# A change to a kernel

A Trainium2 kernel in Tile for eight cores. Each change is traced through the code before it is run; then its result is given, and at the end why.

## The inputs

From the reference program:

~~~python
kernel_name = 'mk_adaln_d1_jaxref_r8_7e01bd'
~~~

The reference program's inputs, by name, type and shape, before any split over the cores:

~~~text
L0_attn_x: bfloat16 [16, 256, 256]
L0_attn_w_qkv: bfloat16 [768, 256]
L0_attn_b_qkv: bfloat16 [768]
L0_attn_w_o: bfloat16 [256, 256]
L0_attn_b_o: bfloat16 [256]
L0_ffn_router_w: bfloat16 [8, 256]
L0_ffn_gate_w: bfloat16 [8, 512, 256]
L0_ffn_up_w: bfloat16 [8, 512, 256]
L0_ffn_down_w: bfloat16 [8, 256, 512]
L0_c: bfloat16 [16, 256]
L0_wmod: bfloat16 [256, 1536]
~~~

## The kernel

This version passes the check below. Parts that the changes do not touch are left out, as marked.

~~~python
from concourse import mybir
from concourse.kernels.custom_comms.operand import get_peer_info
from concourse.libnrt import PhysicalAddress
from concourse.replica_groups import logical_to_physical_core_id
from concourse.masks import make_identity, make_upper_triangular
BF = mybir.dt.bfloat16
F32 = mybir.dt.float32
I32 = mybir.dt.int32
EN = mybir.EngineType
ACT = mybir.ActivationFunctionType
ALU = mybir.AluOpType
X = mybir.AxisListType.X
P = 128
E = 8
def input_shard_spec():
    rows = ("core_a", "core_b", "hbm")
    return {"L0_attn_x": (rows, None, None), "L0_c": (rows, None)}
def kernel(tc, ins, outs):
    nc = tc.nc
    V, S, G, T, SY = nc.vector, nc.scalar, nc.gpsimd, nc.tensor, nc.sync
    x, c = ins["L0_attn_x"], ins["L0_c"]
    wqkv, bqkv = ins["L0_attn_w_qkv"], ins["L0_attn_b_qkv"]
# ... lines 23 to 31 left out
    ):
        def ps(tag, dt=F32):
            return pp.tile([P, 512 if dt == F32 else 1024], dt, name=f"ps{tag}" + ("" if dt == F32 else "h"), tag=tag, bufs={"A": 4, "B": 2, "C": 2}[tag])
        x_sb = cp.tile([P, 4, 256], BF, name="x_sb")
        xv = x[:, :, :].rearrange("b (n p) d -> p (b n) d", p=P)
        SY.dma_start(out=x_sb[:, 0:2, :], in_=xv[:, 0:2, :])
        cT = cp.tile([P, 2, 2], BF, name="cT")
        S.dma_start(out=cT[:].rearrange("p b k -> p (b k)"), in_=c[:, :].rearrange("b (k p) -> p (b k)", p=P), allow_slow_non_contiguous=True)
        wm = [cp.tile([P, 2, 512], BF, name=f"wm{i}") for i in range(3)]
        wmv = wmod[:, :].rearrange("(k p) m -> p k m", p=P)
        S.dma_start(out=wm[0][:], in_=wmv[:, :, 0:512])
        SY.dma_start(out=x_sb[:, 2:4, :], in_=xv[:, 2:4, :])
        S.preload_act_table(ACT.Silu)
        wT = cp.tile([P, 2, 768], BF, name="wT")
        SY.dma_start_transpose(out=wT[:], in_=wqkv[:, :])
        rows = cp.tile([8, P], BF, name="rows")
        G.dma_start(out=rows[0:6, :], in_=bqkv[:].rearrange("(n p) -> n p", p=P))
        G.dma_start(out=rows[6:8, :], in_=bo[:].rearrange("(n p) -> n p", p=P))
        rw_n = cp.tile([8, 256], BF, name="rw_n")
        SY.dma_start(out=rw_n[:], in_=rw[:, :])
        wo_n = cp.tile([P, 2, 256], BF, name="wo_n")
# ... lines 53 to 56 left out
        for e in range(E):
            for lst, nm, src, shp in ((gT, "g", gw, [P, 2, 512]), (uT, "u", uw, [P, 2, 512]), (dT, "d", dw, [P, 4, 256])):
                t = cp.tile(shp, BF, name=f"{nm}T{e}")
                SY.dma_start_transpose(out=t[:], in_=src[e])
                lst.append(t)
        dz = cp.tile([P, 512], BF, name="dz")
        V.memset(dz[:], 0.0)
        def warm(dst, n):
            for _ in range(n):
                T.matmul(dst, lhsT=dz[:, 0:P], rhs=dz[:, 0 : dst.free_size()], start=True, stop=True, skip_group_check=True)
        pz = ps("B")
        warm(pz[:], 7)
        mhalf = cp.tile([P, 4], F32, name="mhalf")
        V.memset(mhalf[:], -0.5)
        ident = cp.tile([P, P], BF, name="ident")
        make_identity(nc, ident[:])
        upper = cp.tile([P, P], BF, name="upper")
        make_upper_triangular(nc, upper[:])
        slot = cp.tile([P, 1], F32, name="slot")
        sl32 = cp.tile([P, 1], I32, name="sl32")
        G.iota(sl32[:], [[1, 1]], base=1, channel_multiplier=1)
        io32 = cp.tile([P, P], I32, name="io32")
        G.iota(io32[:], [[1, P]], base=1, channel_multiplier=0)
        vp = [cp.tile([P, 2, 16, 17], BF, name=f"vp{b}") for b in range(2)]
        for b in range(2):
            V.memset(vp[b][:, :, :, 16:17], 1.0)
        onesq = cp.tile([P, P], BF, name="onesq")
        iota1 = cp.tile([P, P], BF, name="iota1")
        tri = cp.tile([P, 8, 8], F32, name="tri")
        half = cp.tile([P, 2], F32, name="half")
        iv = ident[:].rearrange("p (j n r) -> p n j r", n=2, r=16)
        V.memset(tri[:], 0.0)
        mone = cp.tile([P, 1], F32, name="mone")
        V.memset(mone[:], -1.0)
        V.memset(onesq[:], 1.0)
        eps = cp.tile([P, 1], F32, name="eps")
        V.memset(eps[:], 1e-5)
        hm = cp.tile([P, 2, 4], F32, name="hm")
        def half_masks():
            for n in range(2):
                V.tensor_reduce(hm[:, n, :], iv[:, n], X, ALU.add)
            V.tensor_reduce(half[:], hm[:], X, ALU.add)
        for e in range(1, 8):
            V.memset(tri[:, e, 0:e], 1e-30)
        scf = cp.tile([P, 2, 2], F32, name="scf")
        sch = cp.tile([P, 2, 2], BF, name="sch")
        scl = cp.tile([P, 2, 2], BF, name="scl")
# ... lines 104 to 106 left out
        def mod_part(i, tag):
            pm = ps(tag)
            for m in range(4):
                for n, (k, sc) in enumerate(parts):
                    T.matmul(pm[:, 2 * m : 2 * m + 2], lhsT=wm[i][:, k, 128 * m : 128 * m + 128], rhs=sc[:, :, k], start=n == 0, stop=n == 3)
            return pm
        def mod_copy(i, pm):
            md = cp.tile([P, 2, 2, 2], F32, name=f"mod{i}")
            V.tensor_copy(md[:], pm[:, 0:8].rearrange("p (w k b) -> p w k b", w=2, k=2))
            return md[:, 0], md[:, 1]
        c1 = cp.tile([P, 2, 2], F32, name="c1")
        gab = cp.tile([P, 2, 2, 2], F32, name="gab")
        gaa = cp.tile([P, 2, 2, 2], F32, name="gaa")
        gas = cp.tile([P, 2, 2, 2], F32, name="gas")
        ga = gab[:, 0]
        bcol = cp.tile([P, 4, 2, 2], F32, name="bcol")
        brow = cp.tile([16, P], F32, name="brow")
        bdram = nc.dram_tensor("brow_dram", [16 * P], F32)
        ident32 = cp.tile([P, P], F32, name="ident32")
        bc = cp.tile([P, 4, 2, 256], F32, name="bc")
        def mod_rest(mod1, mod2):
            (ga_r, sb), (cb, gb_r) = mod1, mod2
            for i, src in enumerate((ga_r, gb_r)):
                V.scalar_tensor_tensor(gaa[:, i], src, -1.0, src, ALU.mult, ALU.max)
                V.tensor_scalar(gas[:, i], src, 0.0, 2.0, ALU.is_ge, ALU.mult)
            V.tensor_scalar(gaa[:], gaa[:], 0.25, None, ALU.max)
            V.scalar_tensor_tensor(gab[:], gas[:], -1.0, gaa[:], ALU.add, ALU.mult)
        def mod_cols(mod1, mod2):
            sb, cb = mod1[1], mod2[0]
            dst = [bcol[:, n].rearrange("p b k -> p k b") for n in range(4)]
            V.tensor_scalar(dst[0], cb, 1.0, None, ALU.add)
            V.tensor_copy(dst[1], sb)
            mod_rest(mod1, mod2)
            V.tensor_copy(dst[2], gab[:, 1])
            V.reciprocal(dst[3], gab[:, 1])
        def mod_rows():
            pr = ps("C")
            T.transpose(pr[0:16, 0:P], bcol[:].rearrange("p n b k -> p (n b k)"), ident32[:])
            V.tensor_copy(brow[:], pr[0:16, 0:P])
            scale_wo(0)
            G.dma_start(out=bdram[:].rearrange("(r p) -> r p", p=P), in_=brow[:])
            scale_wo(1)
            G.dma_start(out=bc[:].rearrange("p n b d -> p (n b d)"), in_=bdram[:].partition_broadcast(P))
        cols = cp.tile([P, 8], BF, name="cols")
        kb = cp.tile([P, 2], F32, name="kb")
        qb = cp.tile([P, 2], F32, name="qb")
        bog = cp.tile([P, 2, 2], BF, name="bog")
        rT = cp.tile([P, 2, 8], BF, name="rT")
        woT = [cp.tile([P, 2, 256], BF, name=f"woT{b}") for b in range(2)]
        def bias_columns():
            pt = ps("C", BF)
            T.transpose(pt[:, 0:8], rows[:], ident[0:8, 0:8])
            V.tensor_copy(cols[:], pt[:, 0:8])
            V.tensor_copy(qb[:], cols[:, 0:2])
            V.tensor_copy(kb[:], cols[:, 2:4])
        wogs = [cp.tile([P, 2, 256], BF, name=f"wog{b}") for b in range(2)]
        def scale_wo(b):
            for k in range(2):
                G.tensor_scalar(wogs[b][:, k, :], wo_n[:, k, :], ga[:, k, b : b + 1], None, ALU.mult)
        def out_weights_a(b):
            wog = wogs[b]
            pt = ps("C", BF)
            for t in range(2):
                for k in range(2):
                    T.transpose(pt[:, 256 * t + 128 * k : 256 * t + 128 * k + 128], wog[:, k, 128 * t : 128 * t + 128], ident[:])
            V.tensor_copy(woT[b][:], pt[:, 0:512].rearrange("p (t e) -> p t e", t=2))
        def out_weights_b():
            pb = ps("C")
# ... lines 175 to 178 left out
            bg = wp.tile([P, 2, 2], F32, name="bg")
            V.tensor_tensor(bg[:], ga, cols[:, 6:8].unsqueeze(2).to_broadcast([P, 2, 2]), ALU.mult)
            V.tensor_tensor(bog[:], bg[:], pb[:, 0:4].rearrange("p (m b) -> p m b", m=2), ALU.add)
            pr = ps("C", BF)
# ... lines 183 to 185 left out
        def rstd(mv, n, nm):
            rs = wp.tile([P, n], F32, name=f"rs{nm}")
            V.tensor_scalar(rs[:], mv[:, :, 1], 1e-5, None, ALU.add)
            G.tensor_tensor(rs[:], rs[:], mhalf[:, 0:n], ALU.pow)
            return rs
        hT = cp.tile([P, 2, 2, 256], BF, name="hT")
        mv1 = cp.tile([P, 4, 2], F32, name="mv1")
        hn1 = [cp.tile([P, 2, 256], BF, name=f"hn1{b}") for b in range(2)]
        rs1 = cp.tile([P, 4], F32, name="rs1")
        def norm1(b):
            st = wp.tile([P, 2, 6], F32, name="st1")
            two = slice(2 * b, 2 * b + 2)
            for i in range(2):
                V.bn_stats(st[:, i, :], x_sb[:, 2 * b + i, :])
            for i in range(2):
                V.bn_aggr(mv1[:, 2 * b + i, :], st[:, i, :])
            V.tensor_scalar(rs1[:, two], mv1[:, two, 1], 1e-5, None, ALU.add)
            G.tensor_tensor(rs1[:, two], rs1[:, two], mhalf[:, 0:2], ALU.pow)
        def center1(n):
            V.tensor_scalar(hn1[n // 2][:, n % 2, :], x_sb[:, n, :], mv1[:, n, 0:1], rs1[:, n : n + 1], ALU.subtract, ALU.mult)
        def modulate1(b):
            pts = [ps("C", BF) for k in range(2)]
            for k, pt in enumerate(pts):
                for i in range(2):
                    T.transpose(pt[:, 128 * i : 128 * i + 128], hn1[b][:, i, 128 * k : 128 * k + 128], ident[:])
            for k, pt in enumerate(pts):
                if b == 0 and k == 0:
                    S.activation(hT[:, k, b, :], pt[:, 0:256], ACT.Identity, bias=sa[:, k, b : b + 1], scale=c1[:, k, b : b + 1])
                else:
                    V.tensor_scalar(hT[:, k, b, :], pt[:, 0:256], c1[:, k, b : b + 1], sa[:, k, b : b + 1], ALU.mult, ALU.add)
        qT = cp.tile([P, 2, 2, 2, 256], BF, name="qT")
        kT = cp.tile([P, 2, 2, 256], BF, name="kT")
        def proj_qk(t, b, tags):
            pk = ps(tags[0])
            pq = ps(tags[1]) if len(tags) > 1 else pk
            o = 0 if len(tags) > 1 else 256
            for w, dst in ((1, pk[:, 0:256]), (0, pq[:, o : o + 256])):
                for k in range(2):
                    T.matmul(dst, lhsT=wT[:, k, 256 * w + 128 * t : 256 * w + 128 * t + 128], rhs=hT[:, k, b, :], start=k == 0, stop=k == 1)
            if len(tags) > 1:
                S.activation(kT[:, t, b, :], pk[:, 0:256], ACT.Identity, bias=kb[:, t : t + 1])
            else:
                V.tensor_scalar(kT[:, t, b, :], pk[:, 0:256], kb[:, t : t + 1], None, ALU.add)
            for n in range(2):
                V.tensor_scalar(qT[:, n, t, b, :], pq[:, o : o + 256], qb[:, t : t + 1], half[:, n : n + 1], ALU.add, ALU.mult)
        def proj_v(b):
            pv = ps("C")
            for i in range(2):
                for k in range(2):
                    T.matmul(pv[:, 256 * i : 256 * i + 256], lhsT=hT[:, k, b, 128 * i : 128 * i + 128], rhs=wT[:, k, 512:768], start=k == 0, stop=k == 1)
            V.tensor_copy(vp[b][:, :, :, 0:16], pv[:].rearrange("p (i h r) -> p i h r", i=2, r=16))
        class Group:
            pass
        order = [8 * t + 4 * jj + 2 * j + n for t in range(2) for jj in range(2) for n in range(2) for j in range(2)]
        def scores(G_):
            G_.p = {}
            for o in range(0, 16, 2):
                heads = order[o : o + 2]
                scs = [ps("A") for h in heads]
                for kt in range(2):
                    for h, sc in zip(heads, scs):
                        t, j, n = h // 8, h % 8 // 2, h % 2
                        r = slice(32 * j, 32 * j + 32)
                        T.matmul(sc[:, 256 * kt : 256 * kt + 256], lhsT=kT[r, t, G_.g, 128 * kt : 128 * kt + 128], rhs=qT[r, n, t, G_.g, :], start=True, stop=True)
                for h, sc in zip(heads, scs):
                    G_.p[h] = wp.tile([P, 2, 2, P], BF, name="pT", tag=f"pT{h}", bufs=1)
                    S.activation(G_.p[h][:], sc[:].rearrange("p (k i q) -> p k i q", i=2, k=2), ACT.Exp, scale=0.25)
                yield
        def weigh(G_):
            G_.po = [ps("B") for b in range(2)]
            yield
            for o in range(0, 16, 2):
                for h in order[o : o + 2]:
                    for i in range(2):
                        for kt in range(2):
                            T.matmul(G_.po[i][:, 17 * h : 17 * h + 17], lhsT=G_.p[h][:, kt, i, :], rhs=vp[G_.g][:, kt, h, :], start=kt == 0, stop=kt == 1, skip_group_check=True)
                yield
        def chain(G_, slow=False):
# ... lines 264 to 267 left out
            def inputs(tag, last):
                po = ps(tag)
                for i in range(2):
                    T.matmul(po[:, 256 * i : 256 * i + 256], lhsT=ident[:], rhs=x_sb[:, 2 * g + i, :], start=i == 0, stop=False, skip_group_check=True)
                for i in range(2):
                    for k in range(2):
                        o = 256 * i + 128 * k
                        T.matmul(po[:, o : o + 128], lhsT=bog[:, k, g : g + 1].to_broadcast([P, P]), rhs=ident[:], start=False, stop=last, skip_group_check=True)
                return po
            def flip(dst, src):
                pt = ps("C", BF)
                ptv = pt[:, 0:512].rearrange("p (k q) -> p k q", k=2)
                for i in range(2):
                    for k in range(2):
                        T.transpose(ptv[:, k, 128 * i : 128 * i + 128], src(i, k), ident[:])
                evac(dst[:], ptv)
            G_.x1 = cp.tile([P, 2, 256], F32, name=f"x1{sfx}")
            po = inputs("C", not ahead)
            if not ahead:
                S.copy(G_.x1[:], po[:].rearrange("p (i d) -> p i d", i=2))
            yield
            on = wp.tile([P, 2, 16, 16], BF, name="on")
            G_.rc = cp.tile([P, 2, 16], F32, name=f"rc{sfx}")
            povs = [po[:, 0:272].rearrange("p (h r) -> p h r", r=17) for po in G_.po]
            for b, pov in enumerate(povs):
                V.reciprocal(G_.rc[:, b, :], pov[:, :, 16])
            for b, pov in enumerate(povs):
                V.tensor_tensor(on[:, b], pov[:, :, 0:16], G_.rc[:, b, :].unsqueeze(2).to_broadcast([P, 16, 16]), ALU.mult)
            yield
            oT = wp.tile([P, 2, 256], BF, name="oT")
            flip(oT, lambda i, k: on[:, i, 8 * k : 8 * k + 8, :])
            yield
            if not ahead:
                po = ps("B")
            for i in range(2):
                for k in range(2):
                    T.matmul(po[:, 256 * i : 256 * i + 256], lhsT=oT[:, k, 128 * i : 128 * i + 128], rhs=woT[g][:, k, :], start=not ahead and i == 0 and k == 0, stop=k == 1, skip_group_check=True)
            x1 = po[:].rearrange("p (i d) -> p i d", i=2)
            yield
            st = wp.tile([P, 2, 6], F32, name="st")
            mv = wp.tile([P, 2, 2], F32, name="mv")
            if not ahead:
                V.tensor_tensor(G_.x1[:], G_.x1[:], x1, ALU.add)
                x1 = G_.x1[:]
            for i in range(2):
                V.bn_stats(st[:, i, :], x1[:, i, :])
            for i in range(2):
                V.bn_aggr(mv[:, i, :], st[:, i, :])
            rs = rstd(mv, 2, "f")
            G_.x1_copy = lambda: S.copy(G_.x1[:], x1)
            if slow:
                G_.x1_copy()
            hc = wp.tile([P, 2, 256], F32, name="hc")
            h2 = cp.tile([P, 2, 256], BF, name=f"h2{sfx}")
            def center():
                for i in range(2):
                    V.scalar_tensor_tensor(hc[:, i, :], x1[:, i, :], mv[:, i, 0:1], c1b[:, g, :], ALU.subtract, ALU.mult)
            if ahead:
                center()
            yield
            if not ahead:
                center()
            for i in range(2):
                V.scalar_tensor_tensor(h2[:, i, :], hc[:, i, :], rs[:, i : i + 1], sbb[:, g, :], ALU.mult, ALU.add)
            yield
            G_.h2T = h2T = wp.tile([P, 2, 256], BF, name="h2T")
            flip(h2T, lambda i, k: h2[:, i, 128 * k : 128 * k + 128])
            yield
            pl = ps("C")
            for i in range(2):
                for k in range(2):
                    T.matmul(pl[:, 8 * i : 8 * i + 8], lhsT=h2T[:, k, 128 * i : 128 * i + 128], rhs=rT[:, k, :], start=k == 0, stop=k == 1)
            lg = pl[:, 0:16].rearrange("p (i e) -> p i e", i=2)
            yield
            mx = wp.tile([P, 2], F32, name="mx")
            pe = wp.tile([P, 2, 8], F32, name="pe")
            z = wp.tile([P, 2], F32, name="z")
            z9 = wp.tile([P, 2], F32, name="z9")
            q = wp.tile([P, 2, 8, 8], F32, name="cmpq")
            sx = wp.tile([P, 2, 8], F32, name="sx")
            mask = cp.tile([P, 2, 8], BF, name=f"mask{sfx}")
            w = cp.tile([P, 2, 8], F32, name=f"w{sfx}")
            sl = wp.tile([P, 2, 8], F32, name="sl")
# ... lines 351 to 353 left out
            si = wp.tile([P, 2, 8], F32, name="si")
# ... lines 355 to 374 left out
            pc = ps("C")
# ... lines 376 to 378 left out
                warm(ps("A")[:, 0:256], 4)
            V.reciprocal(z[:], z[:])
            G_.pw = cp.tile([P, 2, 8, 2], F32, name=f"pw{g}")
# ... lines 382 to 384 left out
            sel = wp.tile([P, 2, E, P], BF, name="sel")
            G_.hg = cp.tile([P, 2, E, P], BF, name=f"hg{g}")
            yield
            def select(e2, eng=V, n=2):
                for i in range(2):
                    for e in range(e2, e2 + n):
                        eng.tensor_scalar(sel[:, i, e, :], iota1[:], G_.pos[:, i, e : e + 1], None, ALU.is_equal)
            def gather(e2, evac, n=2):
                pg = ps("C")
                m = 128 * n
                for k in range(2):
                    for i in range(2):
                        T.matmul(pg[:, m * k : m * k + m], lhsT=h2[:, i, 128 * k : 128 * k + 128], rhs=sel[:, i, e2 : e2 + n, :], start=i == 0, stop=i == 1)
                evac(G_.hg[:, :, e2 : e2 + n, :], pg[:, 0 : 2 * m].rearrange("p (k e s) -> p k e s", k=2, e=n))
# ... lines 399 to 419 left out
        def spread(G_):
            G_.selT = cp.tile([P, E, 2, P], BF, name=f"selT{G_.g}")
            pt = ps("C")
            T.transpose(pt[0:32, 0:P], G_.pw[:].rearrange("p n e i -> p (n e i)"), ident32[:])
            row = wp.tile([32, P], BF, name="pwrow")
            S.copy(row[:], pt[0:32, 0:P])
            dram = nc.dram_tensor(f"pw_dram{G_.g}", [2, 16 * P], BF)
            SY.dma_start(out=dram[:, :].rearrange("n (r p) -> (n r) p", p=P), in_=row[:])
            wide = cp.tile([P, 2, E, 2, P], BF, name=f"pww{G_.g}")
            wv = wide[:].rearrange("p n e i q -> p n (e i q)")
            for o in range(0, 16 * P, 8 * P):
                for n in range(2):
                    SY.dma_start(out=wv[:, n, o : o + 8 * P], in_=dram[n, o : o + 8 * P].partition_broadcast(P))
            yield
            for o in range(0, E, 2):
                V.scalar_tensor_tensor(G_.selT[:, o : o + 2], wide[:, 0, o : o + 2], slot[:], wide[:, 1, o : o + 2], ALU.is_equal, ALU.mult)
                yield
        def ffn(gs):
            todo = [(G_, e) for G_ in gs for e in range(E)]
            hs, ys = {}, {}
            def up(n):
                G_, e = todo[n]
                pgu = []
                for wt in (gT[e], uT[e]):
                    pg = ps("A")
                    for m in range(4):
                        for k in range(2):
                            T.matmul(pg[:, 128 * m : 128 * m + 128], lhsT=wt[:, k, 128 * m : 128 * m + 128], rhs=G_.hg[:, k, e, :], start=k == 0, stop=k == 1)
                    pgu.append(pg)
                return pgu
            def glu(n, pgu):
                sg = wp.tile([P, 512], BF, name="sg", bufs=3)
                hs[n] = wp.tile([P, 512], BF, name="hh", bufs=3)
                S.activation(sg[:], pgu[0][:], ACT.Silu)
                V.tensor_tensor(hs[n][:], sg[:], pgu[1][:], ALU.mult)
            def down(n):
                G_, e = todo[n]
                po = ps("A")
                for m in range(4):
                    T.matmul(po[:, 0:256], lhsT=hs[n][:, 128 * m : 128 * m + 128], rhs=dT[e][:, m, :], start=m == 0, stop=m == 3)
                ys[n] = wp.tile([P, 256], BF, name="y", bufs=8)
                S.copy(ys[n][:], po[:, 0:256])
            def scatter(n):
                G_, e = todo[n]
                if e == 0 and not G_.g:
                    G_.acc = ps("B")
                for i in range(2):
                    T.matmul(G_.acc[:, 256 * i : 256 * i + 256], lhsT=G_.selT[:, e, i, :], rhs=ys[n][:], start=e == 0 and i == 0 and not G_.g, stop=e == E - 1, skip_group_check=True)
                if e == E - 1:
                    G_.out = [cp.tile([P, 256], BF, name=f"mine{G_.g}{i}") for i in range(2)]
                    fo = wp.tile([P, 2, 256], F32, name="fo")
                    accv = G_.acc[:].rearrange("p (i d) -> p i d", i=2)
                    for i in range(2):
                        if G_.g:
                            V.tensor_tensor(G_.out[i][:], accv[:, i], gbb[:, G_.g], ALU.mult)
                        else:
                            V.tensor_tensor(fo[:, i], accv[:, i], gbb[:, G_.g], ALU.mult)
                            V.tensor_tensor(G_.out[i][:], fo[:, i], G_.x1[:, i], ALU.add)
            def scatters():
                for n in range(len(todo)):
                    scatter(n)
                    yield
            def experts():
                for n in range(len(todo) + 1):
                    if n < len(todo):
                        pgu = up(n)
                    yield
                    if n < len(todo):
                        glu(n, pgu)
                    yield
                    if n >= 1:
                        down(n - 1)
                    yield
            return experts(), scatters()
        flag = cp.tile([1, 16], F32, name="flag")
        flags = cp.tile([1, 8, 16], F32, name="flags")
        low = cp.tile([1, 1], F32, name="low")
        lowi = cp.tile([1, 1], I32, name="lowi")
        def guard(G_):
            ok = wp.tile([P, 2, 16], F32, name="ok")
            mn = wp.tile([P, 2], F32, name="mn")
            mb = wp.tile([P, 1], BF, name="mb")
            V.tensor_scalar(ok[:], G_.rc[:], 1e30, None, ALU.is_le)
            V.scalar_tensor_tensor(ok[:], G_.rc[:], 1e-30, ok[:], ALU.is_ge, ALU.mult)
            V.tensor_reduce(mn[:, 0:1], ok[:].rearrange("p i h -> p (i h)"), X, ALU.min)
            V.tensor_reduce(mn[:, 1:2], G_.pw[:, 0].rearrange("p e i -> p (e i)"), X, ALU.max)
            V.scalar_tensor_tensor(mb[:], mn[:, 1:2], 128.0, mn[:, 0:1], ALU.is_le, ALU.mult)
            yield
            pf = ps("C")
            T.matmul(pf[0:1, 0:1], lhsT=mb[:], rhs=onesq[:, 0:1], start=True, stop=True)
            V.tensor_copy(flag[:, 8 * G_.g : 8 * G_.g + 8], pf[0:1, 0:1].to_broadcast([1, 8]))
            yield
        def share():
            with tc.collective(replica_groups=[list(range(8))], shared_outs=[flags[:]], sems=1) as cc:
                (recv,) = cc.sems
                inc = cc.remote_dma_broadcast_einops(flags[:], flag[:], remote_sem=recv, repeat="R p f -> S p R f")
                cc.wait_inc(recv, inc, acquire=[flags[:]])
            yield
        def decide(gs):
            V.tensor_reduce(low[:], flags[:].rearrange("p r f -> p (r f)"), X, ALU.min)
            V.tensor_copy(lowi[:], low[:])
            v = nc.values_load(lowi[:], engines=[EN.PE, EN.Activation, EN.DVE, EN.Pool], min_val=0, max_val=128, skip_runtime_bounds_check_because="only compared with a constant")
            with tc.If(v < 128):
                for G_ in gs:
                    safe(G_)
                    send_again(G_)
        def safe(G_):
            F_ = Group()
            g = F_.g = G_.g
            F_.po = [ps("A") for b in range(2)]
            S.preload_act_table(ACT.Exp)
            for i in range(2):
                for h in range(16):
                    t, j, n = h // 8, h % 8 // 2, h % 2
                    r = slice(32 * j, 32 * j + 32)
                    sc = ps("A")
                    T.matmul(sc[:, 0:256], lhsT=qT[r, n, t, g, 128 * i : 128 * i + 128], rhs=kT[r, t, g, :], start=True, stop=True)
                    mx = wp.tile([P, 1], F32, name="smx")
                    V.tensor_reduce(mx[:], sc[:, 0:256], X, ALU.max)
                    V.tensor_scalar(mx[:], mx[:], -0.25, None, ALU.mult)
                    p_ = wp.tile([P, 256], BF, name="sp")
                    S.activation(p_[:], sc[:, 0:256], ACT.Exp, scale=0.25, bias=mx[:])
                    pt = ps("C", BF)
                    for kt in range(2):
                        T.transpose(pt[:, 128 * kt : 128 * kt + 128], p_[:, 128 * kt : 128 * kt + 128], ident[:])
                    pT = wp.tile([P, 256], BF, name="spT")
                    V.tensor_copy(pT[:], pt[:, 0:256])
                    for kt in range(2):
                        T.matmul(F_.po[i][:, 17 * h : 17 * h + 17], lhsT=pT[:, 128 * kt : 128 * kt + 128], rhs=vp[g][:, kt, h, :], start=kt == 0, stop=kt == 1, skip_group_check=True)
            ch = chain(F_, slow=True)
            for _ in range(10):
                next(ch)
            V.reciprocal(F_.z[:], F_.z[:])
            V.tensor_tensor(F_.w[:], F_.pe[:], F_.z[:].unsqueeze(2).to_broadcast([P, 2, 8]), ALU.mult)
            V.tensor_tensor(F_.w[:], F_.w[:], F_.mask[:], ALU.mult)
            acc = wp.tile([P, 2, 256], F32, name="fo")
            for e in range(E):
                hh = wp.tile([P, 4, 256], BF, name="shh", tag="hc")
                for m in range(4):
                    pg = ps("A")
                    for n, wt in enumerate((gT[e], uT[e])):
                        for k in range(2):
                            T.matmul(pg[:, 256 * n : 256 * n + 256], lhsT=wt[:, k, 128 * m : 128 * m + 128], rhs=F_.h2T[:, k, :], start=k == 0, stop=k == 1)
                    sg = wp.tile([P, 256], BF, name="ssg")
                    S.activation(sg[:], pg[:, 0:256], ACT.Silu)
                    V.tensor_tensor(hh[:, m, :], sg[:], pg[:, 256:512], ALU.mult)
                for i in range(2):
                    py = ps("A")
# ... lines 568 to 571 left out
                    else:
                        V.scalar_tensor_tensor(acc[:, i], py[:, 0:256], F_.w[:, i, e : e + 1], acc[:, i], ALU.mult, ALU.add)
            for i in range(2):
                V.tensor_tensor(acc[:, i], acc[:, i], gbb[:, g], ALU.mult)
                V.tensor_tensor(G_.out[i][:], acc[:, i], F_.x1[:, i], ALU.add)
        ov = out[:, :, :].rearrange("(r b) (i p) d -> b p r i d", r=8, p=P)
        def to_rank(arm, r, dst):
            base = arm.logical - arm.logical % 8
            src, to = (PhysicalAddress.from_phys(logical_to_physical_core_id(base + n), node_id=arm.node_id_4) for n in (r, dst))
            return get_peer_info(src, to)
        def send(G_):
            g = G_.g
            with tc.collective(replica_groups=[list(range(8))], shared_outs=[e[:] for e in G_.every], sems=2, alternate_barrier_sems=True) as cc:
                for arm in tc.SwitchCoreId(engines=[EN.Pool], n=128):
                    rank = arm.logical % 8
                    for i, every in enumerate(G_.every):
                        to = to_rank(arm, rank, 0)
                        cc.remote_dma(every[:, rank, :], G_.out[i][:], remote_sem=cc.sems[i], pid=to.peer_pid, routing_id=to.peer_routing_id, dma_engine_mask=to.peer_dma_mask)
                    if rank == 0:
                        inc = sum(to_rank(arm, r, 0).peer_dma_mask.bit_count() for r in range(8))
                        for i, every in enumerate(G_.every):
                            cc.wait_inc(cc.sems[i], inc, acquire=[every[:]])
            for i, every in enumerate(G_.every):
                eng = (SY, SY) if g == 0 else (SY, S)
                for h in range(2):
                    eng[h].dma_start(out=ov[g, :, 4 * h : 4 * h + 4, i], in_=every[:, 4 * h : 4 * h + 4, :])
            yield
        def send_again(G_):
            for i, every in enumerate(G_.every):
                with tc.collective(replica_groups=[list(range(8))], shared_outs=[every[:]], sems=1) as cc:
                    (recv,) = cc.sems
                    inc = cc.remote_dma_broadcast_einops(every[:], G_.out[i][:], remote_sem=recv, repeat="R p f -> S p R f")
                    cc.wait_inc(recv, inc, acquire=[every[:]])
                G.dma_start(out=ov[G_.g, :, :, i], in_=every[:])
        def consts():
            V.tensor_copy(iota1[:], io32[:])
            V.tensor_copy(slot[:], sl32[:])
        def weave(plan, **gens):
            done = dict.fromkeys(gens, -1)
            for word in plan.split():
                name, _, n = word.partition(".")
                for _ in range(int(n) - done[name] if n else 1):
                    next(gens[name])
                    done[name] += 1
        groups = [Group(), Group()]
        for g, G_ in enumerate(groups):
            G_.g = g
        norm1(0)
        V.tensor_copy(sch[:], scf[:])
        V.tensor_tensor(scl[:], scf[:], sch[:], ALU.subtract)
        half_masks()
        V.tensor_copy(ident32[:], ident[:])
        warm(pz[:, 0:256], 4)
        pm0 = mod_part(0, "A")
        for n in range(2):
# ... lines 627 to 634 left out
        def setup():
            proj_qk(1, 0, "B")
            yield
            norm1(1)
            for n in range(2, 4):
                center1(n)
            yield
            pm1, pm2 = mod_part(1, "C"), mod_part(2, "C")
            mod1, mod2 = mod_copy(1, pm1), mod_copy(2, pm2)
            mod_cols(mod1, mod2)
            yield
            mod_rows()
            yield
            proj_v(0)
            yield
            modulate1(1)
            yield
            proj_qk(0, 1, "C")
            yield
            proj_qk(1, 1, "C")
            yield
            proj_v(1)
            yield
            out_weights_a(0)
            yield
            out_weights_a(1)
            yield
            out_weights_b()
            consts()
            for G_ in groups:
                G_.every = [cp.tile([P, 8, 256], BF, name=f"every{G_.g}{i}") for i in range(2)]
                for every in G_.every:
                    G.memset(every[:], 0.0)
            yield
        def residual(G_):
            xg = wp.tile([P, 2, 256], F32, name="xg", tag="fo")
            parts_ = [wp.tile([P, 2, 256], BF, name=f"xg{n}", tag=f"pT{n}", bufs=1) for n in range(2)]
            G.tensor_tensor(xg[:], G_.x1[:], igb[:, G_.g].unsqueeze(1).to_broadcast([P, 2, 256]), ALU.mult)
            yield
            S.copy(parts_[0][:], xg[:])
            G.tensor_tensor(parts_[1][:], xg[:], parts_[0][:], ALU.subtract)
            yield
            G_.acc = ps("B")
            for n, xp in enumerate(parts_):
                T.matmul(G_.acc[:], lhsT=ident[:], rhs=xp[:].rearrange("p i d -> p (i d)"), start=n == 0, stop=False, skip_group_check=True)
            yield
        def load_silu():
            S.preload_act_table(ACT.Silu)
            yield
        def copy_x1(G_):
            G_.x1_copy()
            yield
        def keep_warm(dst):
            while True:
                warm(dst() if callable(dst) else dst, 1)
                yield
        experts, scatters = ffn(groups)
        c1b, sbb, gbb, igb = (bc[:, n] for n in range(4))
        weave(
            "A0.0 S.0 u u A0.1 S.1 u u A0.2 S.2 u A0.3 S.3 u S.4 A0.4 S.5 W0.0 w w S.6 A0.5 W0.2 w S.7 S.8 A0.6 W0.4 w S.9 S.10 A0.7 "
            "S.11 W0.5 w A1.0 K0.0 W0.7 W0.8 K0.1 W1.0 A1.1 A1.2 v v v K0.2 v A1.3 K0.3 v v W1.1 K1.0 A1.4 v W1.2 v v v K0.5 A1.5 "
            "W1.3 v v K0.6 C0 A1.6 v v W1.4 K0.7 v W1.5 K0.8 A1.7 L0 v v v v W1.6 v v v W1.7 W1.8 K0.11 B0.0 K0.13 F.0 K1.1 F.1 K0.14 "
            "K1.2 F.3 F.4 K1.3 F.5 K1.4 F.7 Q.0 K1.5 F.8 F.10 B0.2 K0.15 Q.1 F.11 K1.6 F.13 K1.8 K0.16 F.14 K1.9 F.16 F.17 F.18 K1.10 "
            "R.1 Q.2 F.19 F.20 K1.11 B0.4 F.22 B1.0 K1.12 F.23 R.3 K1.13 F.25 X.0 Y.0 K1.14 F.26 R.5 F.28 B1.2 F.29 R.6 F.31 X.1 Y.1 "
            "Z B1.4 F.32 R.7 O0 "
            "K1.15 F.34 F.35 R.8 K1.16 F.37 F.38 R.9 F.40 F.41 R.11 F.43 F.44 R.12 F.46 F.47 R.13 F.49 F.50 R.15 O1 ",
            A0=scores(groups[0]), A1=scores(groups[1]), W0=weigh(groups[0]), W1=weigh(groups[1]),
            K0=chain(groups[0]), K1=chain(groups[1]), F=experts, R=scatters, S=setup(), L0=load_silu(), C0=copy_x1(groups[0]), X=guard(groups[0]), Y=guard(groups[1]), Z=share(), O0=send(groups[0]), O1=send(groups[1]), B0=spread(groups[0]), B1=spread(groups[1]), Q=residual(groups[1]), u=keep_warm(pz[:, 0:240]), w=keep_warm(lambda: groups[0].po[1][:, 272:512]), v=keep_warm(lambda: groups[1].po[0][:, 272:512]),
        )
        decide(groups)
~~~

## The check

Each version is built for the chip and then run in the instruction-level simulator with its race detector on. The run must end, and the outputs must be finite and agree with the reference within bounds. A version can fail by a data race, a semaphore race, a deadlock, NaN or inf, wrong values, a read of memory that it has not written, or a refusal by the build. The simulator fills memory that was never written with NaN and refuses most reads of bytes that still belong to an earlier tile. Tile gives a tile its slot at its first write; tiles of one tag take their slots in the order in which the code first writes them, while other ready work may be reordered; a deadlock over slots is found when the kernel is built. The race detector takes semaphore waits and drains, with what follows from them, as order. Queue order serves between TensorE's matmuls and transposes, except in the row-tile case below; on another engine it does not order a compute instruction's write after an earlier compute instruction's read, whatever the distance. It also counts as data races, when nothing orders them, two engines on one PSUM bank and 32-partition quadrant, reads included; two matmuls from different row tiles of one tiling mode into one bank and quadrant; and two Pool instructions in which different Q7 cores both read or both write the same 16 partitions, the cores being counted from each operand's start partition. A wait on an engine's compute instruction covers its earlier compute instructions. Most reads of SBUF or PSUM bytes last written under another tensor's name are refused, padding included.

## Change 1, to the kernel above

~~~diff
--- before.py
+++ after.py
@@ -239,26 +239,29 @@
         order = [8 * t + 4 * jj + 2 * j + n for t in range(2) for jj in range(2) for n in range(2) for j in range(2)]
         def scores(G_):
             G_.p = {}
-            for o in range(0, 16, 2):
-                heads = order[o : o + 2]
-                scs = [ps("A") for h in heads]
+            for a in range(8):
+                b, heads = a // 4, order[4 * (a % 4) : 4 * (a % 4) + 4]
+                scs = [ps("A") for j in range(2)]
                 for kt in range(2):
-                    for h, sc in zip(heads, scs):
+                    for m, h in enumerate(heads):
                         t, j, n = h // 8, h % 8 // 2, h % 2
                         r = slice(32 * j, 32 * j + 32)
-                        T.matmul(sc[:, 256 * kt : 256 * kt + 256], lhsT=kT[r, t, G_.g, 128 * kt : 128 * kt + 128], rhs=qT[r, n, t, G_.g, :], start=True, stop=True)
-                for h, sc in zip(heads, scs):
-                    G_.p[h] = wp.tile([P, 2, 2, P], BF, name="pT", tag=f"pT{h}", bufs=1)
-                    S.activation(G_.p[h][:], sc[:].rearrange("p (k i q) -> p k i q", i=2, k=2), ACT.Exp, scale=0.25)
+                        o = 256 * (m // 2) + 128 * kt
+                        T.matmul(scs[m % 2][:, o : o + 128], lhsT=kT[r, t, b, 128 * kt : 128 * kt + 128], rhs=qT[r, n, t, b, 128 * G_.g : 128 * G_.g + 128], start=True, stop=True)
+                for j, sc in enumerate(scs):
+                    p_ = wp.tile([P, 2, 2, P], BF, name="pT", tag=f"pT{2 * a + j}", bufs=1)
+                    S.activation(p_[:], sc[:].rearrange("p (m k q) -> p m k q", m=2, k=2), ACT.Exp, scale=0.25)
+                    for m in range(2):
+                        G_.p[b, heads[2 * m + j]] = p_[:, m]
                 yield
         def weigh(G_):
             G_.po = [ps("B") for b in range(2)]
             yield
-            for o in range(0, 16, 2):
-                for h in order[o : o + 2]:
-                    for i in range(2):
-                        for kt in range(2):
-                            T.matmul(G_.po[i][:, 17 * h : 17 * h + 17], lhsT=G_.p[h][:, kt, i, :], rhs=vp[G_.g][:, kt, h, :], start=kt == 0, stop=kt == 1, skip_group_check=True)
+            for a in range(8):
+                b = a // 4
+                for h in order[4 * (a % 4) : 4 * (a % 4) + 4]:
+                    for kt in range(2):
+                        T.matmul(G_.po[b][:, 17 * h : 17 * h + 17], lhsT=G_.p[b, h][:, kt, :], rhs=vp[b][:, kt, h, :], start=kt == 0, stop=kt == 1, skip_group_check=True)
                 yield
         def chain(G_, slow=False):
             g = G_.g
@@ -268,19 +271,12 @@
             def inputs(tag, last):
                 po = ps(tag)
                 for i in range(2):
-                    T.matmul(po[:, 256 * i : 256 * i + 256], lhsT=ident[:], rhs=x_sb[:, 2 * g + i, :], start=i == 0, stop=False, skip_group_check=True)
+                    T.matmul(po[:, 256 * i : 256 * i + 256], lhsT=ident[:], rhs=x_sb[:, 2 * i + g, :], start=i == 0, stop=False, skip_group_check=True)
                 for i in range(2):
                     for k in range(2):
                         o = 256 * i + 128 * k
-                        T.matmul(po[:, o : o + 128], lhsT=bog[:, k, g : g + 1].to_broadcast([P, P]), rhs=ident[:], start=False, stop=last, skip_group_check=True)
+                        T.matmul(po[:, o : o + 128], lhsT=bog[:, k, i : i + 1].to_broadcast([P, P]), rhs=ident[:], start=False, stop=last, skip_group_check=True)
                 return po
-            def flip(dst, src):
-                pt = ps("C", BF)
-                ptv = pt[:, 0:512].rearrange("p (k q) -> p k q", k=2)
-                for i in range(2):
-                    for k in range(2):
-                        T.transpose(ptv[:, k, 128 * i : 128 * i + 128], src(i, k), ident[:])
-                evac(dst[:], ptv)
             G_.x1 = cp.tile([P, 2, 256], F32, name=f"x1{sfx}")
             po = inputs("C", not ahead)
             if not ahead:
@@ -288,55 +284,68 @@
             yield
             on = wp.tile([P, 2, 16, 16], BF, name="on")
             G_.rc = cp.tile([P, 2, 16], F32, name=f"rc{sfx}")
-            povs = [po[:, 0:272].rearrange("p (h r) -> p h r", r=17) for po in G_.po]
-            for b, pov in enumerate(povs):
-                V.reciprocal(G_.rc[:, b, :], pov[:, :, 16])
-            for b, pov in enumerate(povs):
-                V.tensor_tensor(on[:, b], pov[:, :, 0:16], G_.rc[:, b, :].unsqueeze(2).to_broadcast([P, 16, 16]), ALU.mult)
-            yield
-            oT = wp.tile([P, 2, 256], BF, name="oT")
-            flip(oT, lambda i, k: on[:, i, 8 * k : 8 * k + 8, :])
+            oT = wp.tile([P, 2, 2, P], BF, name="oT")
+            G_.h2T = h2T = wp.tile([P, 2, 2, P], BF, name="h2T")
+            hc = wp.tile([P, 2, 256], F32, name="hc")
+            h2 = cp.tile([P, 2, 256], BF, name=f"h2{sfx}")
+            st = wp.tile([P, 2, 6], F32, name="st")
+            mv = wp.tile([P, 2, 2], F32, name="mv")
+            rs = [None, None]
+            x1 = po[:].rearrange("p (i d) -> p i d", i=2) if ahead else G_.x1[:]
+            def heads(i):
+                pov = G_.po[i][:, 0:272].rearrange("p (h r) -> p h r", r=17)
+                V.reciprocal(G_.rc[:, i, :], pov[:, :, 16])
+                V.tensor_tensor(on[:, i], pov[:, :, 0:16], G_.rc[:, i, :].unsqueeze(2).to_broadcast([P, 16, 16]), ALU.mult)
+            def flip(dst, src):
+                pt = ps("C", BF)
+                for k in range(2):
+                    T.transpose(pt[:, 128 * k : 128 * k + 128], src(k), ident[:])
+                evac(dst, pt[:, 0:256].rearrange("p (k q) -> p k q", k=2))
+            def project(i):
+                for k in range(2):
+                    T.matmul(po[:, 256 * i : 256 * i + 256], lhsT=oT[:, i, k, :], rhs=woT[i][:, k, :], start=not ahead and i == 0 and k == 0, stop=k == 1, skip_group_check=True)
+            def stats(i):
+                if not ahead:
+                    V.tensor_tensor(G_.x1[:, i], G_.x1[:, i], po[:, 256 * i : 256 * i + 256], ALU.add)
+                V.bn_stats(st[:, i, :], x1[:, i, :])
+                V.bn_aggr(mv[:, i, :], st[:, i, :])
+                rs[i] = rstd(mv[:, i : i + 1, :], 1, f"f{i}")
+            def modulate(i):
+                V.scalar_tensor_tensor(hc[:, i, :], x1[:, i, :], mv[:, i, 0:1], c1b[:, i, :], ALU.subtract, ALU.mult)
+                V.scalar_tensor_tensor(h2[:, i, :], hc[:, i, :], rs[i][:], sbb[:, i, :], ALU.mult, ALU.add)
+            heads(0)
+            yield
+            flip(oT[:, 0], lambda k: on[:, 0, 8 * k : 8 * k + 8, :])
             yield
             if not ahead:
                 po = ps("B")
-            for i in range(2):
-                for k in range(2):
-                    T.matmul(po[:, 256 * i : 256 * i + 256], lhsT=oT[:, k, 128 * i : 128 * i + 128], rhs=woT[g][:, k, :], start=not ahead and i == 0 and k == 0, stop=k == 1, skip_group_check=True)
-            x1 = po[:].rearrange("p (i d) -> p i d", i=2)
-            yield
-            st = wp.tile([P, 2, 6], F32, name="st")
-            mv = wp.tile([P, 2, 2], F32, name="mv")
-            if not ahead:
-                V.tensor_tensor(G_.x1[:], G_.x1[:], x1, ALU.add)
-                x1 = G_.x1[:]
-            for i in range(2):
-                V.bn_stats(st[:, i, :], x1[:, i, :])
-            for i in range(2):
-                V.bn_aggr(mv[:, i, :], st[:, i, :])
-            rs = rstd(mv, 2, "f")
+            project(0)
+            yield
+            stats(0)
+            yield
+            heads(1)
+            yield
+            flip(oT[:, 1], lambda k: on[:, 1, 8 * k : 8 * k + 8, :])
+            yield
+            project(1)
+            yield
+            modulate(0)
+            yield
+            stats(1)
             G_.x1_copy = lambda: S.copy(G_.x1[:], x1)
             if slow:
                 G_.x1_copy()
-            hc = wp.tile([P, 2, 256], F32, name="hc")
-            h2 = cp.tile([P, 2, 256], BF, name=f"h2{sfx}")
-            def center():
-                for i in range(2):
-                    V.scalar_tensor_tensor(hc[:, i, :], x1[:, i, :], mv[:, i, 0:1], c1b[:, g, :], ALU.subtract, ALU.mult)
-            if ahead:
-                center()
-            yield
-            if not ahead:
-                center()
-            for i in range(2):
-                V.scalar_tensor_tensor(h2[:, i, :], hc[:, i, :], rs[:, i : i + 1], sbb[:, g, :], ALU.mult, ALU.add)
-            yield
-            G_.h2T = h2T = wp.tile([P, 2, 256], BF, name="h2T")
-            flip(h2T, lambda i, k: h2[:, i, 128 * k : 128 * k + 128])
+            yield
+            flip(h2T[:, 0], lambda k: h2[:, 0, 128 * k : 128 * k + 128])
+            yield
+            modulate(1)
+            yield
+            flip(h2T[:, 1], lambda k: h2[:, 1, 128 * k : 128 * k + 128])
             yield
             pl = ps("C")
             for i in range(2):
                 for k in range(2):
-                    T.matmul(pl[:, 8 * i : 8 * i + 8], lhsT=h2T[:, k, 128 * i : 128 * i + 128], rhs=rT[:, k, :], start=k == 0, stop=k == 1)
+                    T.matmul(pl[:, 8 * i : 8 * i + 8], lhsT=h2T[:, i, k, :], rhs=rT[:, k, :], start=k == 0, stop=k == 1)
             lg = pl[:, 0:16].rearrange("p (i e) -> p i e", i=2)
             yield
             mx = wp.tile([P, 2], F32, name="mx")
@@ -471,9 +480,9 @@
                     accv = G_.acc[:].rearrange("p (i d) -> p i d", i=2)
                     for i in range(2):
                         if G_.g:
-                            V.tensor_tensor(G_.out[i][:], accv[:, i], gbb[:, G_.g], ALU.mult)
+                            V.tensor_tensor(G_.out[i][:], accv[:, i], gbb[:, i], ALU.mult)
                         else:
-                            V.tensor_tensor(fo[:, i], accv[:, i], gbb[:, G_.g], ALU.mult)
+                            V.tensor_tensor(fo[:, i], accv[:, i], gbb[:, i], ALU.mult)
                             V.tensor_tensor(G_.out[i][:], fo[:, i], G_.x1[:, i], ALU.add)
             def scatters():
                 for n in range(len(todo)):
@@ -528,12 +537,12 @@
             g = F_.g = G_.g
             F_.po = [ps("A") for b in range(2)]
             S.preload_act_table(ACT.Exp)
-            for i in range(2):
+            for b in range(2):
                 for h in range(16):
                     t, j, n = h // 8, h % 8 // 2, h % 2
                     r = slice(32 * j, 32 * j + 32)
                     sc = ps("A")
-                    T.matmul(sc[:, 0:256], lhsT=qT[r, n, t, g, 128 * i : 128 * i + 128], rhs=kT[r, t, g, :], start=True, stop=True)
+                    T.matmul(sc[:, 0:256], lhsT=qT[r, n, t, b, 128 * g : 128 * g + 128], rhs=kT[r, t, b, :], start=True, stop=True)
                     mx = wp.tile([P, 1], F32, name="smx")
                     V.tensor_reduce(mx[:], sc[:, 0:256], X, ALU.max)
                     V.tensor_scalar(mx[:], mx[:], -0.25, None, ALU.mult)
@@ -545,9 +554,9 @@
                     pT = wp.tile([P, 256], BF, name="spT")
                     V.tensor_copy(pT[:], pt[:, 0:256])
                     for kt in range(2):
-                        T.matmul(F_.po[i][:, 17 * h : 17 * h + 17], lhsT=pT[:, 128 * kt : 128 * kt + 128], rhs=vp[g][:, kt, h, :], start=kt == 0, stop=kt == 1, skip_group_check=True)
+                        T.matmul(F_.po[b][:, 17 * h : 17 * h + 17], lhsT=pT[:, 128 * kt : 128 * kt + 128], rhs=vp[b][:, kt, h, :], start=kt == 0, stop=kt == 1, skip_group_check=True)
             ch = chain(F_, slow=True)
-            for _ in range(10):
+            for _ in range(16):
                 next(ch)
             V.reciprocal(F_.z[:], F_.z[:])
             V.tensor_tensor(F_.w[:], F_.pe[:], F_.z[:].unsqueeze(2).to_broadcast([P, 2, 8]), ALU.mult)
@@ -559,7 +568,7 @@
                     pg = ps("A")
                     for n, wt in enumerate((gT[e], uT[e])):
                         for k in range(2):
-                            T.matmul(pg[:, 256 * n : 256 * n + 256], lhsT=wt[:, k, 128 * m : 128 * m + 128], rhs=F_.h2T[:, k, :], start=k == 0, stop=k == 1)
+                            T.matmul(pg[:, 256 * n : 256 * n + 256], lhsT=wt[:, k, 128 * m : 128 * m + 128], rhs=F_.h2T[:, :, k, :], start=k == 0, stop=k == 1)
                     sg = wp.tile([P, 256], BF, name="ssg")
                     S.activation(sg[:], pg[:, 0:256], ACT.Silu)
                     V.tensor_tensor(hh[:, m, :], sg[:], pg[:, 256:512], ALU.mult)
@@ -572,9 +581,9 @@
                     else:
                         V.scalar_tensor_tensor(acc[:, i], py[:, 0:256], F_.w[:, i, e : e + 1], acc[:, i], ALU.mult, ALU.add)
             for i in range(2):
-                V.tensor_tensor(acc[:, i], acc[:, i], gbb[:, g], ALU.mult)
+                V.tensor_tensor(acc[:, i], acc[:, i], gbb[:, i], ALU.mult)
                 V.tensor_tensor(G_.out[i][:], acc[:, i], F_.x1[:, i], ALU.add)
-        ov = out[:, :, :].rearrange("(r b) (i p) d -> b p r i d", r=8, p=P)
+        ov = out[:, :, :].rearrange("(r b) (g p) d -> g p r b d", r=8, p=P)
         def to_rank(arm, r, dst):
             base = arm.logical - arm.logical % 8
             src, to = (PhysicalAddress.from_phys(logical_to_physical_core_id(base + n), node_id=arm.node_id_4) for n in (r, dst))
@@ -620,6 +629,7 @@
         V.tensor_copy(sch[:], scf[:])
         V.tensor_tensor(scl[:], scf[:], sch[:], ALU.subtract)
         half_masks()
+        norm1(1)
         V.tensor_copy(ident32[:], ident[:])
         warm(pz[:, 0:256], 4)
         pm0 = mod_part(0, "A")
@@ -635,9 +645,9 @@
         def setup():
             proj_qk(1, 0, "B")
             yield
-            norm1(1)
             for n in range(2, 4):
                 center1(n)
+            modulate1(1)
             yield
             pm1, pm2 = mod_part(1, "C"), mod_part(2, "C")
             mod1, mod2 = mod_copy(1, pm1), mod_copy(2, pm2)
@@ -645,13 +655,11 @@
             yield
             mod_rows()
             yield
+            proj_qk(0, 1, "C")
+            yield
+            proj_qk(1, 1, "C")
+            yield
             proj_v(0)
-            yield
-            modulate1(1)
-            yield
-            proj_qk(0, 1, "C")
-            yield
-            proj_qk(1, 1, "C")
             yield
             proj_v(1)
             yield
@@ -669,7 +677,7 @@
         def residual(G_):
             xg = wp.tile([P, 2, 256], F32, name="xg", tag="fo")
             parts_ = [wp.tile([P, 2, 256], BF, name=f"xg{n}", tag=f"pT{n}", bufs=1) for n in range(2)]
-            G.tensor_tensor(xg[:], G_.x1[:], igb[:, G_.g].unsqueeze(1).to_broadcast([P, 2, 256]), ALU.mult)
+            G.tensor_tensor(xg[:], G_.x1[:], igb, ALU.mult)
             yield
             S.copy(parts_[0][:], xg[:])
             G.tensor_tensor(parts_[1][:], xg[:], parts_[0][:], ALU.subtract)
@@ -691,14 +699,14 @@
         experts, scatters = ffn(groups)
         c1b, sbb, gbb, igb = (bc[:, n] for n in range(4))
         weave(
-            "A0.0 S.0 u u A0.1 S.1 u u A0.2 S.2 u A0.3 S.3 u S.4 A0.4 S.5 W0.0 w w S.6 A0.5 W0.2 w S.7 S.8 A0.6 W0.4 w S.9 S.10 A0.7 "
-            "S.11 W0.5 w A1.0 K0.0 W0.7 W0.8 K0.1 W1.0 A1.1 A1.2 v v v K0.2 v A1.3 K0.3 v v W1.1 K1.0 A1.4 v W1.2 v v v K0.5 A1.5 "
-            "W1.3 v v K0.6 C0 A1.6 v v W1.4 K0.7 v W1.5 K0.8 A1.7 L0 v v v v W1.6 v v v W1.7 W1.8 K0.11 B0.0 K0.13 F.0 K1.1 F.1 K0.14 "
-            "K1.2 F.3 F.4 K1.3 F.5 K1.4 F.7 Q.0 K1.5 F.8 F.10 B0.2 K0.15 Q.1 F.11 K1.6 F.13 K1.8 K0.16 F.14 K1.9 F.16 F.17 F.18 K1.10 "
-            "R.1 Q.2 F.19 F.20 K1.11 B0.4 F.22 B1.0 K1.12 F.23 R.3 K1.13 F.25 X.0 Y.0 K1.14 F.26 R.5 F.28 B1.2 F.29 R.6 F.31 X.1 Y.1 "
-            "Z B1.4 F.32 R.7 O0 "
-            "K1.15 F.34 F.35 R.8 K1.16 F.37 F.38 R.9 F.40 F.41 R.11 F.43 F.44 R.12 F.46 F.47 R.13 F.49 F.50 R.15 O1 ",
+            "A0.0 S.0 u u A0.1 S.1 u u A0.2 S.2 u A0.3 S.3 u S.4 A0.4 u S.5 S.6 A0.5 W0.0 w S.7 W0.2 A0.6 w W0.3 S.8 W0.4 S.9 A0.7 "
+            "S.10 W0.5 K0.0 K0.1 w K0.2 A1.0 W0.6 K0.3 K0.4 W0.7 w W0.8 K0.5 W1.0 A1.1 v K0.6 v v K0.7 K0.8 A1.2 v v W1.1 K0.9 K0.10 "
+            "A1.3 v v W1.2 K0.11 K1.0 A1.4 v v K0.12 W1.3 v v K0.13 C0 A1.5 W1.4 K1.1 v K0.14 K1.2 A1.6 v W1.5 K0.15 K1.3 v A1.7 L0 "
+            "W1.6 K1.4 v v W1.7 W1.8 K0.17 B0.0 K0.19 F.0 K1.5 F.1 K0.20 K1.6 F.3 F.4 K1.7 F.5 K1.9 F.7 Q.0 K1.11 F.8 F.10 B0.2 K0.21 "
+            "Q.1 F.11 K1.12 F.13 K1.14 K0.22 F.14 K1.15 F.16 F.17 F.18 K1.16 R.1 Q.2 F.19 F.20 K1.17 B0.4 F.22 B1.0 K1.18 F.23 R.3 "
+            "K1.19 F.25 X.0 Y.0 K1.20 F.26 R.5 F.28 B1.2 F.29 R.6 F.31 X.1 Y.1 Z B1.4 F.32 R.7 O0 K1.21 F.34 F.35 R.8 K1.22 F.37 F.38 "
+            "R.9 F.40 F.41 R.11 F.43 F.44 R.12 F.46 F.47 R.13 F.49 F.50 R.15 O1 ",
             A0=scores(groups[0]), A1=scores(groups[1]), W0=weigh(groups[0]), W1=weigh(groups[1]),
-            K0=chain(groups[0]), K1=chain(groups[1]), F=experts, R=scatters, S=setup(), L0=load_silu(), C0=copy_x1(groups[0]), X=guard(groups[0]), Y=guard(groups[1]), Z=share(), O0=send(groups[0]), O1=send(groups[1]), B0=spread(groups[0]), B1=spread(groups[1]), Q=residual(groups[1]), u=keep_warm(pz[:, 0:240]), w=keep_warm(lambda: groups[0].po[1][:, 272:512]), v=keep_warm(lambda: groups[1].po[0][:, 272:512]),
+            K0=chain(groups[0]), K1=chain(groups[1]), F=experts, R=scatters, S=setup(), L0=load_silu(), C0=copy_x1(groups[0]), X=guard(groups[0]), Y=guard(groups[1]), Z=share(), O0=send(groups[0]), O1=send(groups[1]), B0=spread(groups[0]), B1=spread(groups[1]), Q=residual(groups[1]), u=keep_warm(pz[:, 0:240]), w=keep_warm(lambda: groups[0].po[1][:, 272:512]), v=keep_warm(lambda: groups[1].po[1][:, 272:512]),
         )
         decide(groups)
~~~

### Trace

1. The diff in order.
   - `scores`: eight steps `a`, batch `b = a // 4`, four heads per step, two "A" banks, tags `pT{2a+j}`, `G_.p` keyed by `(b, h)`.
   - `weigh`: `po[b]` is now per batch, the group being a query half.
   - `chain`: `x_sb[:, 2*i+g]`, `bog[..., i]`, and per-batch helpers `heads`, `flip`, `project`, `stats`, `modulate`; new tags `rsf0`, `rsf1`; layouts `oT`, `h2T` become `[P, i, k, q]`.
   - `scatter`, `safe`, `ov`, `residual`: batch index `i` in place of `g`; 16 `next` calls.
   - `norm1(1)` and `modulate1(1)` move up; `setup` is reordered; the plan is rewritten; `v` targets `po[1]`.

2. Scores arithmetic. `order` begins 0,2,1,3,4,6,5,7. For a=0, m=0..3 gives heads 0,2,1,3 with j=0,1,0,1. `scs[m % 2]` gets heads 0 and 1 (rows 0-31) in bank one and heads 2 and 3 (rows 32-63) in bank two. For a=1: 4,6,5,7, j=2,3,2,3. For a=7: 12,14,13,15, again 2,3,2,3. Does a bank ever take two row tiles at once? No: each bank holds one j per step, and reuse of a slot waits for the Exp that reads it. The row-tile collision that the Trainium skill's PSUM page warns about is not met.

3. Columns. `o = 256 * (m // 2) + 128 * kt` gives 0,128,256,384, which fills 512 fp32, one bank. The view `(m k q)` has the same order, and `heads[2*m + j]` for j=0 gives heads[0], heads[2], the contents of `scs[0]`. Every matmul is its own start/stop group, so a cleared bit loses no sum.

4. Inputs for b=1 under group 0. Does A0.4 run before its kT? `setup` indices now: 0 proj_qk(1,0), 1 center+modulate1(1), 2 mod columns, 3 rows, 4 proj_qk(0,1), 5 proj_qk(1,1), 6 and 7 proj_v, 8 and 9 out_weights_a, 10 the rest. The plan has S.4 before A0.4 (t=0,b=1), and S.5, S.6 before A0.5; A0.6 (t=1,b=1) follows. A0.2 (t=1,b=0) follows S.0. W0.2 (b=0) follows S.6, and W0.5 (a=4,b=1) follows S.7. All have producers traced earlier.

5. The moved `norm1(1)`: its bytes come from the second x_sb DMA, and `mhalf` is memset earlier. `center1(2)` and `center1(3)` read mv1 and rs1 columns 2,3 from it. `modulate1(1)` at S.1 uses two "C" tiles with nothing held there for long yet. `c1` and `sa` carry both batches; their writers lie partly in left-out lines, before the same function is needed for batch 0.

6. `pT` slots, bufs=1. A1.0 writes pT0, pT1, last read by W0.1; W0.5 precedes it. A1.1 follows W0.8, so later tags are also read out. `residual` reuses pT0 and pT1 after W1.1. Size 2*2*128*2 = 1024 bytes equals `xg{n}` at 2*256*2. No wait runs backwards.

7. Chain counts. New yields: 0 inputs, 1 heads(0), 2 flip, 3 project(0), 4 stats(0), 5 heads(1), 6 flip, 7 project(1), 8 modulate(0), 9 stats(1), 10 flip, 11 modulate(1), 12 flip, 13 logits. The old logits were 7, so every later index shifts by 6: K0.11 to K0.17, K0.16 to K0.22, K1.16 to K1.22. `safe` goes from 10 to 16. This agrees.

8. Reads of `po`. heads(0) at K0.1 needs W0.4, and W0.5 came; heads(1) at K0.5 follows W0.8. For group 1, "W1.4 K1.1" and W1.8 before K1.5. Each reads columns 0:272, and sixteen heads of 17 fill them. Warm matmuls write 272:512 of `po[1]`; the last `w` precedes K0.5, the last `v` precedes K1.5. Can their start flag break an accumulation? kt=0 and kt=1 are adjacent in trace order and take the same tile as lhsT, so both are ready together; no warm is traced between them.

9. "B" slots, two. pz and S.0's tile give way to the first w-written `po[1]`, then `po[0]`. For group 1, v first-writes `po[1]` into a slot freed by heads(0) or heads(1) of group 0, both traced by K0.5. Then W1.1 takes the other. K1's project(0) at K1.3 needs the slot freed by heads(0) at K1.1: free. R's acc comes after heads(1) freed `po[1]`, and Q.2's after stats(1) at K1.9. Is there a cycle, project(0) waiting on heads(1)? No, one slot is already free.

10. "C" slots, two. The definition of `ahead` is left out; `C0` on group 0 shows that group's x1 living in PSUM. It then holds one slot from K0.0 to C0. Between these come flips, logits and K1.0's `inputs`, which is copied out at once for a group not ahead. Each takes one slot and gives it back, so the second slot circulates. The two-tile users S.1, S.2 and S.10 are before K0.0. No deadlock.

11. Written bits in the residual bank. Ahead: start only at `inputs` i==0; that clears the bank, the i=1 half overwrites, and project(0), project(1) add. Not ahead: project(0) k=0 starts, which clears columns 256:512 also; project(1) k=0 much later overwrites there and k=1 adds. Nothing else starts in that bank between them. The Trainium skill's PSUM page describes exactly this bank-wide clear. stats(0) reads between the projects on VectorE; Tile's same-bank tracking orders that with project(1).

12. Closures. `project` and `stats` read `po` from `chain`, so the later `po = ps("B")` is seen; `inputs` has its own. `rs[i]` is `[P, 1]`: `mv[:, i:i+1, :]` gives `[:, :, 1]` of one column, `mhalf[:, 0:1]`. `modulate` takes `rs[i][:]` as scalar: legal. rs[0] is set at K.4 before K.8, rs[1] at K.9 before K.11. `x1_copy` is set at K0.9, and C0 runs after K0.13.

13. Shared wp tags (`on`, `oT`, `hc`, `h2T`, `st`, `mv`): K1 first writes `on` at K1.1, `oT` at K1.2, `hc` at K1.8; K0's readers ended by K0.13, traced earlier. Even with one buffer this moves forward.

14. Indices. Token tile of batch i, half g is `x_sb` slot 2i+g, matching `(b n)`. `bog[:, k, i]`, `woT[i]`, `c1b[:, i]`, `gbb[:, i]` and whole `igb` all take the batch. `ov` as `g p r b d` sends out[i] to batch i, half g. In `safe`, queries are 128g.., keys `kT[r,t,b]`, and rhs `F_.h2T[:, :, k, :]` is 2 by 128 into 256 columns, as `gather` already feeds `sel`.

15. Routing lines are partly left out. The visible ones index by i and expert; an expert count above 128 goes to `safe`. Q.0 reads group 1's x1 after K1.9. Space grows only by one small tile.

16. Weighing: no fault is met. The riskiest access is group 0's read of batch 1 keys and heads at A0.4, closed by S.4 in the plan; next is project(1) adding into a bank started by project(0), closed by the single start condition. The left-out lines leave some doubt. The forecast is a pass.

Verdict before the run: it passes the check (chance of passing: 85 in 100).

### Result

The version passed the check.

## Why change 1 passed

A near version deadlocked:

~~~text
concourse.bass_interp.DeadlockException: Deadlock detected!
Tile psB_918 (needed by I-919, InstMatmult from kernel.py::306) is waiting for a slot of tag 'B' of pool 'ps' (bufs=2); all of that tag's slots are held by psB_706, psB_707.
If the tiles on a line above must be live at the same time, raise bufs= for their tag or give some of them another tag.
Core 0, ins I-920, InstMatmult from kernel.py::306 deadlocked waiting for instruction I-919, InstMatmult from kernel.py::306 to start in instruction I-920
Core 0, ins I-921, InstMatmult from kernel.py::66 deadlocked waiting for instruction I-920, InstMatmult from kernel.py::306 to start in instruction I-921
[cut]
~~~

From that version to this one:

~~~diff
--- before.py
+++ after.py
@@ -705,8 +705,8 @@
             "W1.6 K1.4 v v W1.7 W1.8 K0.17 B0.0 K0.19 F.0 K1.5 F.1 K0.20 K1.6 F.3 F.4 K1.7 F.5 K1.9 F.7 Q.0 K1.11 F.8 F.10 B0.2 K0.21 "
             "Q.1 F.11 K1.12 F.13 K1.14 K0.22 F.14 K1.15 F.16 F.17 F.18 K1.16 R.1 Q.2 F.19 F.20 K1.17 B0.4 F.22 B1.0 K1.18 F.23 R.3 "
-            "K1.19 F.25 X.0 Y.0 K1.20 F.26 R.5 F.28 B1.2 F.29 R.6 F.31 X.1 Y.1 Z B1.4 F.32 R.7 O0 "
-            "K1.15 F.34 F.35 R.8 K1.16 F.37 F.38 R.9 F.40 F.41 R.11 F.43 F.44 R.12 F.46 F.47 R.13 F.49 F.50 R.15 O1 ",
+            "K1.19 F.25 X.0 Y.0 K1.20 F.26 R.5 F.28 B1.2 F.29 R.6 F.31 X.1 Y.1 Z B1.4 F.32 R.7 O0 K1.21 F.34 F.35 R.8 K1.22 F.37 F.38 "
+            "R.9 F.40 F.41 R.11 F.43 F.44 R.12 F.46 F.47 R.13 F.49 F.50 R.15 O1 ",
             A0=scores(groups[0]), A1=scores(groups[1]), W0=weigh(groups[0]), W1=weigh(groups[1]),
-            K0=chain(groups[0]), K1=chain(groups[1]), F=experts, R=scatters, S=setup(), L0=load_silu(), C0=copy_x1(groups[0]), X=guard(groups[0]), Y=guard(groups[1]), Z=share(), O0=send(groups[0]), O1=send(groups[1]), B0=spread(groups[0]), B1=spread(groups[1]), Q=residual(groups[1]), u=keep_warm(pz[:, 0:240]), w=keep_warm(lambda: groups[0].po[1][:, 272:512]), v=keep_warm(lambda: groups[1].po[0][:, 272:512]),
+            K0=chain(groups[0]), K1=chain(groups[1]), F=experts, R=scatters, S=setup(), L0=load_silu(), C0=copy_x1(groups[0]), X=guard(groups[0]), Y=guard(groups[1]), Z=share(), O0=send(groups[0]), O1=send(groups[1]), B0=spread(groups[0]), B1=spread(groups[1]), Q=residual(groups[1]), u=keep_warm(pz[:, 0:240]), w=keep_warm(lambda: groups[0].po[1][:, 272:512]), v=keep_warm(lambda: groups[1].po[1][:, 272:512]),
         )
         decide(groups)
~~~

The tightest place is tag 'B' with its two slots. At K1.3 `project(0)` needs one for `po = ps("B")`, while `groups[1].po` holds both: W1.5, earlier in the plan, has already written `po[1]`. So `po[0]` must have had its last access by then. Its last matmuls are W1.4, and `heads(0)` at K1.1 reads it. The line that keeps this right is `v=keep_warm(lambda: groups[1].po[1][:, 272:512])`: the `v` matmuls after K1.3 write only `po[1]`, and the last precedes `heads(1)` at K1.5.

The near version aimed `v` at `po[0]`. A `v` follows K1.3 directly, so `po[0]` was still due a write and its slot was not free. That fits the message: psB_918 waits for 'B', held by psB_706 and psB_707, likely group 1's pair. I-919 and I-920 at one source line are likely the two `project(0)` matmuls, and I-921, at another line, likely that `v` warm matmul queued behind them. The rule is the message's: a tile waits until a slot of its tag is free.

The near plan also ended with K1.15 and K1.16, already passed, so `int(n) - done[name]` gives no step and K1.21 and K1.22 never come. That fault was not reached (not run); this version has them.

On a chip. No chip run of this version is shown, and a pass in the simulator leaves that open.

The trace in hindsight. The forecast was right. Step 9 decided it: `project(0)` takes the slot that `heads(0)` at K1.1 releases. Step 8 supplies the other half, that the `v` matmuls write `po[1]` and end before K1.5. Step 9 did not join them into the point that a `v` on `po[0]` would keep that slot, and step 16 named A0.4 as the riskiest access instead. The counts recheck: logits 7 to 13, `next` calls 10 to 16, 1024 bytes for `pT`. Step 5 rested on left-out writers of `c1` and `sa`, step 10 on the left-out definition of `ahead`, step 15 on left-out routing lines; the pass settles those doubts for the check.

To carry over. When a split lets one PSUM tile of a pair be released early so that a later tile of the same tag can take its slot, check that no filler write traced after the later tile's first write goes to the one meant to be free.
